# A change to a kernel

A Trainium2 kernel in Tile for eight cores. Each change is traced through the code before it is run; then its result is given, and at the end why.

## The inputs

From the reference program:

~~~python
kernel_name = 'mk_flamingo_gated_d1_seqx_r4_15c073'
~~~

The reference program's inputs, by name, type and shape, before any split over the cores:

~~~text
x: bfloat16 [4, 1024, 256]
ctx_1024: bfloat16 [4, 77, 256]
fside_1xSxS2_0: bfloat16 [1, 1024, 77]
g_xattn: bfloat16 [1]
g_ffn: bfloat16 [1]
L0_xattn_W1: bfloat16 [256, 256]
L0_xattn_b1: bfloat16 [256]
L0_xattn_W2: bfloat16 [256, 256]
L0_xattn_b2: bfloat16 [256]
L0_ffn_router_w: bfloat16 [256, 8]
L0_ffn_router_b: bfloat16 [8]
L0_ffn_w1: bfloat16 [8, 256, 2048]
L0_ffn_w2: bfloat16 [8, 1024, 256]
~~~

## The kernel

This version passes the check below.

~~~python
import concourse.bass as bass
from concourse import mybir, dve_ops
from concourse.libnrt import PhysicalAddress, get_dma_mask_from_physical, logical_to_physical_core_id
BF = mybir.dt.bfloat16
F32 = mybir.dt.float32
F16 = mybir.dt.float16
I16 = mybir.dt.int16
ALU = mybir.AluOpType
ACTF = mybir.ActivationFunctionType
AX = mybir.AxisListType
ENG = mybir.EngineType
BIG = 3.3895313892515355e38
GROUPS = [list(range(8))]
def input_shard_spec():
    return {
        "x": (("core_a", "core_b"), "hbm", None),
        "ctx_1024": (("core_a", "core_b"), None, None),
        "fside_1xSxS2_0": (None, "hbm", None),
    }
def kernel(tc, ins, outs):
    nc = tc.nc
    V, S, G, T = nc.vector, nc.scalar, nc.gpsimd, nc.tensor
    w1_d, w2_d = ins["L0_ffn_w1"], ins["L0_ffn_w2"]
    with tc.sbuf_pool(name="sb", bufs=1) as sb:
        def mk(name, shape, dt=F32, **k):
            return sb.tile(shape, dt, name=name, **k)
        fin = mk("fin", [128, 4, 256], BF)
        every = mk("every", [128, 8, 4, 256], BF)
        x2 = mk("x2", [128, 4, 256])
        x2n = mk("x2n", [128, 4, 256], BF)
        coef2 = mk("coef2", [128, 4])
        P = mk("P", [128, 4, 512], BF)
        PT = mk("PT", [128, 4, 4, 128], BF)
        yc = mk("yc", [128, 3 * 576], BF)
        idb = mk("idb", [128, 128], BF)
        ones = mk("ones", [128, 128], BF)
        gt = mk("gt", [128, 2])
        with tc.manual_schedule(engines={ENG.PE, ENG.DVE, ENG.Activation, ENG.Pool, ENG.SP}):
            body(tc, nc, V, S, G, T, ins, mk, sb, w1_d, w2_d, fin, x2, x2n, coef2, P, PT, yc, idb, ones, gt)
        ov = outs[0].rearrange("b (h p c) d -> p (b h) c d", h=2, c=4)
        with tc.collective(replica_groups=GROUPS, shared_outs=[every[:]], sems=4) as cc:
            for arm in tc.SwitchCoreId([ENG.Pool, ENG.SP, ENG.Activation], n=128):
                r = arm.logical % 8
                base = arm.logical - r
                phys = [logical_to_physical_core_id(base + q) for q in range(8)]
                if r != 0:
                    pa = PhysicalAddress.from_phys(phys[0], node_id=arm.pa.node_id)
                    mask = get_dma_mask_from_physical(phys[r], phys[0])
                    for c in range(4):
                        cc.remote_dma(every[:, r, c, :], fin[:, c, :], remote_sem=cc.sems[c], pid=pa.pnc, routing_id=pa.rid, dma_engine_mask=mask)
                else:
                    cc.wait_entry_barrier(synchronizes=[every[:]])
                    inc = sum(bin(get_dma_mask_from_physical(phys[q], phys[0])).count("1") for q in range(1, 8))
                    nc.scalar.dma_start(out=ov[:, 0], in_=fin[:])
                    for c in range(4):
                        cc.wait_inc(cc.sems[c], inc, acquire=[every[:, 1:8, c, :]])
                        eng = nc.sync if c % 2 == 0 else nc.scalar
                        eng.dma_start(out=ov[:, 1:8, c, :], in_=every[:, 1:8, c, :])
def body(tc, nc, V, S, G, T, ins, mk, sb, w1_d, w2_d, fin, x2, x2n, coef2, P, PT, yc, idb, ones, gt):
    x_d, ctx_d, mask_d = ins["x"], ins["ctx_1024"], ins["fside_1xSxS2_0"]
    cxx = mk("cxx", [77, 264], BF)
    W1 = mk("W1", [128, 2, 256], BF)
    W2 = mk("W2", [128, 2, 256], BF)
    x = mk("x", [128, 4, 256], BF)
    mask = mk("mask", [128, 4, 77], BF)
    brow = mk("brow", [1, 512], BF)
    Rw = mk("Rw", [128, 2, 8], BF)
    rowc = mk("rowc", [1, 10], BF)
    ctx = cxx[:, 0:256]
    S.preload_act_table_set("natural_log_exp_and_others")
    nc.sync.dma_start(out=ctx, in_=ctx_d[0])
    nc.scalar.dma_start(out=W1[:], in_=ins["L0_xattn_W1"].rearrange("(k p) d -> p k d", p=128))
    nc.sync.dma_start(out=W2[:], in_=ins["L0_xattn_W2"].rearrange("(k p) d -> p k d", p=128))
    nc.scalar.dma_start(out=x[:], in_=x_d[0].rearrange("(p c) d -> p c d", c=4))
    nc.sync.dma_start(out=brow[:, 0:256], in_=ins["L0_xattn_b1"].rearrange("(o e) -> o e", o=1))
    nc.sync.dma_start(out=brow[:, 256:512], in_=ins["L0_xattn_b2"].rearrange("(o e) -> o e", o=1))
    nc.scalar.dma_start(out=mask[:], in_=mask_d[0].rearrange("(p c) d -> p c d", c=4))
    nc.scalar.dma_start(out=Rw[:], in_=ins["L0_ffn_router_w"].rearrange("(k p) e -> p k e", p=128))
    zz = mk("zz", [128, 256], BF)
    xsb = mk("xsb", [128, 1536], BF)
    tri = mk("tri", [128, 128], BF)
    iot = mk("iot", [128, 512], F16)
    epsc = mk("epsc", [128, 1])
    segm = mk("segm", [128, 4, 8])
    ec = mk("ec", [128, 33], BF)
    V.memset(zz[:], 0.0)
    V.memset(ones[:], 1.0)
    V.memset(epsc[:], 1e-5)
    V.memset(segm[:], 1.0)
    V.memset(segm[:, :, 0:1], 0.0)
    V.memset(ec[:, 0:1], 0.0)
    V.memset(xsb[:, 1024:1536], 0.0)
    G.affine_select(out=idb[:], in_=ones[:], pattern=[[-1, 128]], compare_op=ALU.is_equal, fill=0.0, base=0, channel_multiplier=1)
    G.dma_start(out=rowc[:, 0:8], in_=ins["L0_ffn_router_b"].rearrange("(o e) -> o e", o=1))
    G.dma_start(out=rowc[:, 8:9], in_=ins["g_xattn"].rearrange("(o e) -> o e", o=1))
    G.dma_start(out=rowc[:, 9:10], in_=ins["g_ffn"].rearrange("(o e) -> o e", o=1))
    G.affine_select(out=tri[:], in_=ones[:], pattern=[[1, 128]], compare_op=ALU.is_gt, fill=0.0, base=0, channel_multiplier=-1)
    G.iota(iot[:], pattern=[[1, 512]], base=0, channel_multiplier=0, allow_small_or_imprecise_dtypes=True)
    w1 = [mk(f"w1_{e}", [128, 2, 2048], BF) for e in range(8)]
    w2 = [mk(f"w2_{e}", [128, 8, 256], BF) for e in range(8)]
    for e in range(8):
        nc.sync.dma_start(out=w1[e][:], in_=w1_d[e].rearrange("(k p) h -> p k h", p=128))
        nc.sync.dma_start(out=w2[e][:], in_=w2_d[e].rearrange("(f p) d -> p f d", p=128))
    with tc.psum_pool(name="psA", bufs=1) as pA:
        def pt(name):
            return pA.tile([128, 4, 128], BF, name=name, tag="t", bufs=2)
        def ptf(name):
            return pA.tile([128, 512], F32, name=name, tag="t", bufs=2)
        def pm(name):
            return pA.tile([128, 512], F32, name=name, tag="m", bufs=2)
        def mm(out, l, r, start=False, stop=True):
            T.matmul(out, l, r, start=start, stop=stop, skip_group_check=True)
        t_c = pt("t_c")
        m_h = pm("m_h")
        av = [pA.tile([128, 512], F32, name=f"av{c}") for c in range(4)]
        ex, cb, sm, tb = av[0][:, 272:274], av[0][:, 280:357], av[1][:, 272:320], av[2]
        def warm(n, dst=None):
            dst = av[3][:, 0:256] if dst is None else dst
            for _ in range(n):
                mm(dst, zz[:, 0:128], zz[:], start=True)
        warm(13)
        ctxT = mk("ctxT", [128, 2, 77], BF)
        W1T = mk("W1T", [128, 2, 256], BF)
        W2T = mk("W2T", [128, 2, 256], BF)
        for k in range(2):
            T.transpose(t_c[:, k, 0:77], cxx[:, k * 128:(k + 1) * 128], idb[0:77, 0:77])
        S.copy(ctxT[:], t_c[:, 0:2, 0:77])
        for W, WT, eng in ((W1, W1T, V.tensor_copy), (W2, W2T, S.copy)):
            t = pt("t_w")
            for k in range(2):
                for o in range(2):
                    T.transpose(t[:, k * 2 + o, :], W[:, o, k * 128:(k + 1) * 128], idb[:])
            eng(WT[:].rearrange("p k d -> p (k d)"), t[:].rearrange("p a b -> p (a b)"))
        warm(2)
        def split(name, m, scale=None):
            hi, lo = mk(name + "h", [128, 2, 77], BF), mk(name + "l", [128, 2, 77], BF)
            src = m[:, 0:154].rearrange("p (k n) -> p k n", k=2)
            if scale is None:
                S.copy(hi[:], src)
                V.tensor_tensor(lo[:], src, hi[:], ALU.subtract)
            else:
                S.activation(hi[:], src, ACTF.Copy, scale=scale)
                V.scalar_tensor_tensor(lo[:], src, scale, hi[:], ALU.mult, ALU.subtract)
            return hi, lo
        def part(m, w, r, start=False, stop=False):
            for o in range(2):
                for k in range(2):
                    mm(m[:, o * 77:(o + 1) * 77], w[:, k, o * 128:(o + 1) * 128], r[:, k, :], start=start and o == 0 and k == 0, stop=stop and k == 1)
        def bias(m, lo):
            for o in range(2):
                mm(m[:, o * 77:(o + 1) * 77], brow[0:1, lo + o * 128:lo + (o + 1) * 128], ones[0:1, 0:77], stop=False)
        part(m_h, W1T, ctxT, start=True)
        bias(m_h, 0)
        for o in range(2):
            for k in range(2):
                mm(ex[:, o:o + 1], W1T[:, k, o * 128:(o + 1) * 128], ones[:, 0:1], start=(k == 0 and o == 0), stop=(k == 1))
        hh, hl = split("h", m_h)
        nm1 = mk("nm1", [128, 2])
        W1f = mk("W1f", [128, 2, 256])
        W1h = mk("W1h", [128, 2, 256], BF)
        W1l = mk("W1l", [128, 2, 256], BF)
        S.activation(nm1[:], ex, ACTF.Copy, scale=-1.0 / 256)
        for o in range(2):
            G.tensor_scalar(W1f[:, o, :], W1[:, o, :], nm1[:, o:o + 1], None, ALU.add)
        xT = mk("xT", [128, 2, 4, 128], BF)
        bb = mk("bb", [128, 4, 128], BF)
        for j in range(4):
            mm(tb[:, j * 128:(j + 1) * 128], brow[0:1, j * 128:(j + 1) * 128], ones[0:1, :], start=True)
        tx = []
        for k in range(2):
            t = pt("t_x")
            for c in range(4):
                T.transpose(t[:, c, :], x[:, c, k * 128:(k + 1) * 128], idb[:])
            tx.append(t)
            if k == 0:
                m_kp = pm("m_kp")
                part(m_kp, W2T, hh, start=True)
                bias(m_kp, 256)
                part(m_kp, W2T, hl, stop=True)
        S.copy(bb[:].rearrange("p a b -> p (a b)"), tb[:])
        st = mk("st", [128, 4, 6])
        mv = mk("mv", [128, 4, 2])
        V.bn_stats(st[:, 0, :], x[:, 0, :])
        V.bn_stats(st[:, 1, :], x[:, 1, :])
        warm(1)
        kph, kpl = split("kp", m_kp, 1.0 / 16)
        for o in range(2):
            S.activation(W1h[:, o, :], W1[:, o, :], ACTF.Identity, bias=nm1[:, o:o + 1])
        V.tensor_copy(xT[:, 0], tx[0][:])
        m_u = pm("m_u")
        part(m_u, W2, kph, start=True)
        part(m_u, W2, kpl, stop=True)
        for o in range(2):
            mm(cb, bb[:, 2 + o, :], kph[:, o, :], start=(o == 0), stop=False)
        for o in range(2):
            mm(cb, bb[:, 2 + o, :], kpl[:, o, :], stop=False)
        mm(sm[:, 0:10], ones[0:1, :], rowc[:], start=True)
        for k in range(2):
            mm(sm[:, 16:24], ones[:], Rw[:, k, :], stop=(k == 1))
        warm(1)
        uh, ul = split("u", m_u)
        S.copy(xT[:, 1], tx[1][:])
        G.tensor_tensor(W1l[:], W1f[:], W1h[:], ALU.subtract)
        V.bn_stats(st[:, 2, :], x[:, 2, :])
        V.bn_stats(st[:, 3, :], x[:, 3, :])
        m_M = pm("m_M")
        for o in range(2):
            mm(cb, bb[:, o, :], uh[:, o, :], stop=False)
        part(m_M, W1h, uh, start=True)
        for o in range(2):
            mm(cb, bb[:, o, :], ul[:, o, :], stop=(o == 1))
        part(m_M, W1h, ul)
        part(m_M, W1l, uh, stop=True)
        lnv = mk("lnv", [128, 4])
        nrs = mk("nrs", [128, 4])
        std = mk("std", [128, 4, 1])
        for c in range(4):
            V.bn_aggr(mv[:, c, :], st[:, c, :])
        S.activation(lnv[:], mv[:, :, 1], ACTF.Ln, bias=epsc[:])
        S.activation(std[:, :, 0], lnv[:], ACTF.Exp, scale=0.5)
        ms = mk("ms", [128, 4, 77])
        mc = mk("mc", [128, 4, 77])
        G.tensor_tensor(ms[:], mask[:], std[:].to_broadcast([128, 4, 77]), ALU.mult)
        warm(2)
        mh, ml = split("M", m_M)
        S.activation(nrs[:], lnv[:], ACTF.Exp, scale=-0.5)
        for c in range(4):
            V.scalar_tensor_tensor(mc[:, c, :], cb, std[:, c, :], ms[:, c, :], ALU.mult, ALU.add)
        V.tensor_scalar(nrs[:], nrs[:], -1.0, None, ALU.mult)
        sps = pm("m_s")
        spv = sps[:, 0:308].rearrange("p (c n) -> p c n", c=4)
        for c in range(4):
            for k in range(2):
                mm(spv[:, c, :], xT[:, k, c, :], mh[:, k, :], start=(k == 0 and c == 0), stop=False)
        for c in range(4):
            for k in range(2):
                mm(spv[:, c, :], xT[:, k, c, :], ml[:, k, :], stop=(k == 1))
        Rp = mk("Rp", [128, 2, 8])
        Rh = mk("Rh", [128, 2, 8], BF)
        Rl = mk("Rl", [128, 2, 8], BF)
        crl = mk("crl", [77, 8], BF)
        rbs = mk("rbs", [128, 1, 8])
        gq = mk("gq", [128, 2])
        sc = mk("sc", [128, 4, 77])
        nmx = mk("nmx", [128, 4])
        pe = mk("pe", [128, 4, 77])
        ssum = mk("ssum", [128, 4])
        for c in range(4):
            V.custom_op(dve_ops.TENSOR_TENSOR_REDUCE_ADD_MIN, out=sc[:, c, :], in0=spv[:, c, :], in1=mc[:, c, :],
                        s0=BIG, s1=nrs[:, c:c + 1], accum_out=nmx[:, c:c + 1])
            S.activation(pe[:, c, :], sc[:, c, :], ACTF.Exp, scale=-1.0, bias=nmx[:, c:c + 1], accum_out=ssum[:, c:c + 1])
        for k in range(2):
            V.scalar_tensor_tensor(Rp[:, k, :], sm[:, 16:24], -1.0 / 256, Rw[:, k, :], ALU.mult, ALU.add)
        V.tensor_scalar(gq[:], sm[:, 8:10], 40.0, -40.0, ALU.min, ALU.max)
        V.tensor_copy(Rh[:], Rp[:])
        V.tensor_copy(rbs[:, 0, :], sm[:, 0:8])
        V.tensor_tensor(Rl[:], Rp[:], Rh[:], ALU.subtract)
        S.activation(gq[:], gq[:], ACTF.Exp, scale=-2.0)
        for c in range(4):
            mm(av[c][:, 0:256], idb[:], x[:, c, :], start=True, stop=False)
        cr = ptf("cr")
        for k in range(2):
            mm(cr[0:77, 0:8], ctxT[:, k, :], Rh[:, k, :], start=(k == 0), stop=False)
            mm(cr[0:77, 0:8], ctxT[:, k, :], Rl[:, k, :], stop=(k == 1))
        zt = pm("m_z")
        zv = zt[:, 0:32].rearrange("p (c e) -> p c e", c=4)
        for c in range(4):
            for k in range(2):
                mm(zv[:, c, :], xT[:, k, c, :], Rh[:, k, :], start=(k == 0 and c == 0), stop=False)
                mm(zv[:, c, :], xT[:, k, c, :], Rl[:, k, :], stop=False)
        S.copy(cxx[:, 256:264], cr[0:77, 0:8])
        rcs = mk("rcs", [128, 4, 1])
        rg = mk("rg", [128, 4, 1])
        V.reciprocal(rcs[:, :, 0], ssum[:])
        V.tensor_scalar(gt[:], gq[:], 1.0, None, ALU.add)
        V.tensor_scalar(gq[:], gq[:], -1.0, 1.0, ALU.mult, ALU.add)
        V.reciprocal(gt[:], gt[:])
        V.tensor_tensor(gt[:], gt[:], gq[:], ALU.mult)
        V.tensor_tensor(crl[:], cr[0:77, 0:8], cxx[:, 256:264], ALU.subtract)
        ph = mk("ph", [128, 4, 77], BF)
        pl = mk("pl", [128, 4, 77], BF)
        phT = mk("phT", [77, 4, 128], BF)
        plT = mk("plT", [77, 4, 128], BF)
        th, tl = pt("t_h"), pt("t_l")
        for q in range(2):
            cs = slice(2 * q, 2 * q + 2)
            V.scalar_tensor_tensor(ph[:, cs, :], pe[:, cs, :], gt[:, 0:1], rcs[:, cs, :].to_broadcast([128, 2, 77]), ALU.mult, ALU.mult)
            if q == 0:
                V.tensor_scalar(rg[:, :, 0], rcs[:, :, 0], gt[:, 0:1], None, ALU.mult)
            for c in range(2 * q, 2 * q + 2):
                V.scalar_tensor_tensor(pl[:, c, :], pe[:, c, :], rg[:, c, :], ph[:, c, :], ALU.mult, ALU.subtract)
            for c in range(2 * q, 2 * q + 2):
                T.transpose(th[0:77, c, :], ph[:, c, :], idb[:])
            S.copy(phT[:, cs, :], th[0:77, cs, :])
            for c in range(2 * q, 2 * q + 2):
                T.transpose(tl[0:77, c, :], pl[:, c, :], idb[:])
            if q == 0:
                S.copy(plT[:, cs, :], tl[0:77, cs, :])
            else:
                V.tensor_copy(plT[:, cs, :], tl[0:77, cs, :])
        st2 = mk("st2", [128, 4, 6])
        mv2 = mk("mv2", [128, 4, 2])
        for c in range(4):
            mm(av[c][:, 0:256], phT[:, c, :], cxx[:, 0:256], stop=False)
            mm(av[c][:, 0:256], plT[:, c, :], cxx[:, 0:256])
            mm(zv[:, c, :], phT[:, c, :], cxx[:, 256:264], stop=False)
            mm(zv[:, c, :], plT[:, c, :], cxx[:, 256:264], stop=False)
            mm(zv[:, c, :], phT[:, c, :], crl[:])
            V.bn_stats(st2[:, c, :], av[c][:, 0:256])
        for c in range(4):
            V.bn_aggr(mv2[:, c, :], st2[:, c, :])
        rs2 = mk("rs2", [128, 4, 1])
        nmr = mk("nmr", [128, 4])
        S.activation(rs2[:, :, 0], mv2[:, :, 1], ACTF.Ln, bias=epsc[:])
        S.activation(rs2[:, :, 0], rs2[:, :, 0], ACTF.Exp, scale=-0.5)
        dmy = ptf("dmy")
        warm(12, dmy[:, 0:256])
        lg = mk("lg", [128, 4, 8])
        lm = mk("lm", [128, 4, 1])
        eq = mk("eq", [128, 4, 8])
        cu = mk("cu", [128, 4, 8])
        oh = mk("oh", [128, 8, 4], BF)
        ge = mk("ge", [128, 4, 8])
        gs = mk("gs", [128, 4])
        V.tensor_tensor(lg[:], zv, rs2[:].to_broadcast([128, 4, 8]), ALU.mult)
        V.scalar_tensor_tensor(nmr[:], mv2[:, :, 0], -1.0, rs2[:, :, 0], ALU.mult, ALU.mult)
        V.tensor_tensor(lg[:], lg[:], rbs[:].to_broadcast([128, 4, 8]), ALU.add)
        V.tensor_reduce(out=lm[:, :, 0], in_=lg[:], axis=AX.X, op=ALU.max)
        for c in range(4):
            S.activation(x2n[:, c, :], av[c][:, 0:256], ACTF.Identity, bias=nmr[:, c:c + 1], scale=rs2[:, c, :])
        V.tensor_tensor(eq[:], lg[:], lm[:].to_broadcast([128, 4, 8]), ALU.is_equal)
        V.tensor_tensor_scan(cu[:].rearrange("p c e -> p (c e)"), segm[:].rearrange("p c e -> p (c e)"), eq[:].rearrange("p c e -> p (c e)"), 0.0, ALU.mult, ALU.add)
        V.scalar_tensor_tensor(oh[:].rearrange("p e c -> p c e"), cu[:], 1.0, eq[:], ALU.is_equal, ALU.mult)
        ohf = oh[:].rearrange("p e c -> p (e c)")
        V.tensor_tensor_scan(ec[:, 1:33], ones[:, 0:32], ohf, 0.0, ALU.mult, ALU.add)
        V.tensor_tensor(ge[:], lg[:], lm[:].to_broadcast([128, 4, 8]), ALU.subtract)
        cnt = ptf("cnt")
        mm(cnt[:, 0:32], tri[:], ohf, start=True, stop=False)
        mm(cnt[:, 0:32], ones[:], ec[:, 0:32])
        mm(cnt[:, 64:97], ones[:], ec[:])
        warm(3, dmy[:, 0:256])
        slo = mk("slo", [128, 8, 4])
        slot = mk("slot", [128, 4])
        V.tensor_tensor(slo[:], cnt[:, 0:32].rearrange("p (e c) -> p e c", e=8), oh[:], ALU.mult)
        V.tensor_reduce(out=slot[:], in_=slo[:].rearrange("p e c -> p c e"), axis=AX.X, op=ALU.add)
        for c in range(4):
            V.tensor_scalar(P[:, c, :], iot[:], slot[:, c:c + 1], None, ALU.is_equal)
        bss = mk("bss", [1, 36])
        S.copy(bss[:, 0:33], cnt[0:1, 64:97])
        S.activation(ge[:], ge[:], ACTF.Exp)
        for c in range(4):
            S.copy(x2[:, c, :], av[c][:, 0:256])
        S.preload_act_table_set("silu_and_others")
        io = mk("io", [1, 24], I16)
        nn = mk("nn", [1, 8])
        big = mk("big", [1, 1], mybir.dt.int32)
        b4 = bss[:].rearrange("p (e c) -> p e c", c=4)
        G.tensor_tensor(nn[:], b4[:, 1:9, 0], b4[:, 0:8, 0], ALU.subtract)
        G.tensor_scalar(io[:, 16:24], nn[:], 1.0, None, ALU.max)
        V.tensor_reduce(out=big[:], in_=nn[:], axis=AX.X, op=ALU.max)
        G.tensor_copy(io[:, 0:8], b4[:, 0:8, 0])
        G.tensor_scalar(io[:, 8:16], b4[:, 0:8, 0], 511.0, None, ALU.min)
    def regs(eng, nm, lo):
        r = [eng.alloc_register(f"{nm}{i}") for i in range(8)]
        eng.load(r, io[0:1, lo:lo + 8])
        return r
    def shp(eng, nr, base, second):
        sr = [eng.shape_register(base + i) for i in range(8)]
        for i in range(0, 8, 4):
            eng.move_shape(sr[i:i + 4], [[(1, nr[j])] + second for j in range(i, i + 4)])
        return sr
    why = "prefix sums of 512 one-hot tokens lie in range"
    xr = [mk(f"xr{e}", [128, 2, 512], BF) for e in range(8)]
    with tc.psum_pool(name="psB", bufs=1, reuse_waits="tile") as pB:
        xs = pB.tile([128, 2, 512], F32, name="xs")
        for k in range(2):
            for c in range(4):
                T.matmul(xs[:, k, :], x2n[:, c, k * 128:(k + 1) * 128], P[:, c, :], start=(c == 0), stop=(c == 3), skip_group_check=True)
        S.copy(xsb[:, 0:512], xs[:, 0, :])
        S.copy(xsb[:, 512:768], xs[:, 1, 0:256])
        V.tensor_copy(xsb[:, 768:1024], xs[:, 1, 256:512])
    nT = regs(T, "nT", 16)
    nS = regs(S, "nS", 16)
    nV = regs(V, "nV", 16)
    oC = regs(V, "oC", 8)
    oV = regs(V, "oV", 0)
    shT = shp(T, nT, 0, [])
    shV = shp(V, nV, 0, [])
    shV2 = shp(V, nV, 8, [(512, 2)])
    shV3 = shp(V, nV, 16, [(576, 2)])
    oC = [nc.s_assert_within(V.snap(r), 0, 511, skip_runtime_bounds_check_because=why) for r in oC]
    oV = [nc.s_assert_within(V.snap(r), 0, 512, skip_runtime_bounds_check_because=why) for r in oV]
    nbig = nc.values_load(big[0:1, 0:1], engines=[ENG.PE, ENG.DVE, ENG.Activation], min_val=0, max_val=512, skip_runtime_bounds_check_because=why)
    semx = [tc.alloc_semaphore(f"semx{e}") for e in range(8)]
    semy = tc.alloc_semaphore("semy")
    def fetch(e):
        with tc.tile_critical(done={(semx[e], 1): [xsb, xr[e]]}):
            V.custom_op(
                dve_ops.TENSOR_SCALAR_MUL_SAT,
                out=xr[e][:].shape_from_register(shV2[e]),
                in0=xsb[:, bass.ds(oC[e], 1024)].rearrange("p (k n) -> p k n", k=2).shape_from_register(shV2[e]),
                s0=1.0, s1=1.0, imm2=BIG,
            ).then_inc(semx[e], 1)
    def store(e, y, sh, n):
        with tc.tile_critical(done={(semy, 1): [y, yc]}):
            V.custom_op(
                dve_ops.TENSOR_SCALAR_MUL_SAT,
                out=yc[:, bass.ds(oV[e], 1152)].rearrange("p (k n) -> p k n", k=2)[:, :, 0:n].shape_from_register(shV3[e]),
                in0=y[:].shape_from_register(sh[e]),
                s0=1.0, s1=1.0, imm2=BIG,
            ).then_inc(semy, 1)
    def experts(F, cap):
        tg = f"{cap}"
        yb = 2
        with tc.psum_pool(name="psC" + tg, bufs=1, reuse_waits="tile") as pC:
            shS = shp(S, nS, 0, [] if F == 1 else [(cap, F)])
            shY = shV2 if F == 1 else shp(V, nV, 24, [(cap, 2)])
            nu = 8 // F
            units = [(e, f) for e in range(8) for f in range(nu)]
            hs, yt = {}, {}
            def first(u):
                e, fu = units[u]
                sh = shT[e]
                a = pC.tile([128, F, cap], F32, name="a" + tg, tag="ag", bufs=8 - 4 // F)
                g = pC.tile([128, F, cap], F32, name="g" + tg, tag="ag", bufs=8 - 4 // F)
                for dst, base in ((a, 0), (g, 1024)):
                    for j in range(F):
                        col = base + (fu * F + j) * 128
                        for k in range(2):
                            T.matmul(dst[:, j, :].shape_from_register(sh), w1[e][:, k, col:col + 128], xr[e][:, k, 0:cap].shape_from_register(sh), start=(k == 0), stop=(k == 1))
                sl = sb.tile([128, F, cap], BF, name="sl" + tg, tag="sl", bufs=3)
                h = sb.tile([128, F, cap], BF, name="h" + tg, tag="h", bufs=3)
                q = (lambda t: t[:, 0, :]) if F == 1 else (lambda t: t[:])
                S.activation(q(sl).shape_from_register(shS[e]), q(a).shape_from_register(shS[e]), ACTF.Silu)
                for j in range(F):
                    V.custom_op(dve_ops.TENSOR_MUL_SAT, out=h[:, j, :].shape_from_register(shV[e]), in0=g[:, j, :].shape_from_register(shV[e]),
                                in1=sl[:, j, :].shape_from_register(shV[e]), s0=BIG, s1=-BIG)
                hs[u] = h
            def second(u):
                e, fu = units[u]
                sh = shT[e]
                if fu == 0:
                    yt[e] = pC.tile([128, 2, cap], F32, name="y" + tg, tag="y", bufs=2)
                y = yt[e]
                for j in range(F):
                    for dk in range(2):
                        f = fu * F + j
                        T.matmul(y[:, dk, :].shape_from_register(sh), w2[e][:, f, dk * 128:(dk + 1) * 128], hs[u][:, j, :].shape_from_register(sh),
                                 start=(f == 0 and (dk == 0 or F == 1)), stop=(f == 7), skip_group_check=True)
                if fu == nu - 1:
                    store(e, y, shY, cap)
            fetch(0)
            LA = 2
            N = len(units)
            for u in range(N + LA):
                if u < N:
                    first(u)
                    if units[u][1] == 0 and units[u][0] < 7:
                        fetch(units[u][0] + 1)
                if u >= LA:
                    second(u - LA)
                if u in (2 * nu + 2, 3 * nu + 2, 4 * nu + 2, 5 * nu + 2):
                    b = (u - 2 * nu - 2) // nu
                    t = pC.tile([128, 4, 128], BF, name="ptp" + tg, tag="ag", bufs=8 - 4 // F)
                    for c in range(4):
                        T.transpose(t[:, c, :], P[:, c, b * 128:(b + 1) * 128], idb[:])
                    V.tensor_copy(PT[:, b], t[:])
    with tc.If(nbig > 256) as cond:
        experts(1, 512)
    with cond.Else():
        experts(2, 256)
    V.tensor_reduce(out=gs[:], in_=ge[:], axis=AX.X, op=ALU.add)
    V.reciprocal(coef2[:], gs[:])
    V.tensor_scalar(coef2[:], coef2[:], gt[:, 1:2], None, ALU.mult)
    with tc.psum_pool(name="psD", bufs=1, reuse_waits="tile") as pD:
        ys = mk("ys", [128, 4, 256], BF)
        yT = [pD.tile([128, 2, 256], BF, name=f"yT{q}") for q in range(2)]
        for b in range(4):
            for dk in range(2):
                T.transpose(yT[b // 2][:, b % 2, dk * 128:(dk + 1) * 128], yc[:, dk * 576 + b * 128:dk * 576 + (b + 1) * 128], idb[:])
        S.copy(ys[:, 0:2, :], yT[0][:])
        V.tensor_copy(ys[:, 2:4, :], yT[1][:])
        for c in range(4):
            o = pD.tile([128, 256], F32, name="o", tag="o", bufs=4)
            for b in range(4):
                T.matmul(o[:], PT[:, b, c, :], ys[:, b, :], start=(b == 0), stop=(b == 3))
            V.scalar_tensor_tensor(fin[:, c, :], o[:], coef2[:, c:c + 1], x2[:, c, :], ALU.mult, ALU.add)
~~~

## The check

Each version is built for the chip and then run in the instruction-level simulator with its race detector on. The run must end, and the outputs must be finite and agree with the reference within bounds. A version can fail by a data race, a semaphore race, a deadlock, NaN or inf, wrong values, a read of memory that it has not written, or a refusal by the build. The simulator fills memory that was never written with NaN and refuses most reads of bytes that still belong to an earlier tile. Tile gives a tile its slot at its first write; tiles of one tag take their slots in the order in which the code first writes them, while other ready work may be reordered; a deadlock over slots is found when the kernel is built. The race detector takes semaphore waits and drains, with what follows from them, as order. Queue order serves between TensorE's matmuls and transposes, except in the row-tile case below; on another engine it does not order a compute instruction's write after an earlier compute instruction's read, whatever the distance. It also counts as data races, when nothing orders them, two engines on one PSUM bank and 32-partition quadrant, reads included; two matmuls from different row tiles of one tiling mode into one bank and quadrant; and two Pool instructions in which different Q7 cores both read or both write the same 16 partitions, the cores being counted from each operand's start partition. A wait on an engine's compute instruction covers its earlier compute instructions. Most reads of SBUF or PSUM bytes last written under another tensor's name are refused, padding included.

## Change 1, to the kernel above

~~~diff
--- before.py
+++ after.py
@@ -76,8 +76,9 @@
     nc.sync.dma_start(out=brow[:, 256:512], in_=ins["L0_xattn_b2"].rearrange("(o e) -> o e", o=1))
     nc.scalar.dma_start(out=mask[:], in_=mask_d[0].rearrange("(p c) d -> p c d", c=4))
     nc.scalar.dma_start(out=Rw[:], in_=ins["L0_ffn_router_w"].rearrange("(k p) e -> p k e", p=128))
+    consts = {e: {v: e.to_reg(v) for v in vs} for e, vs in ((T, (1,)), (S, (1, 2, 256)), (V, (1, 2, 256, 512, 576)))}
     zz = mk("zz", [128, 256], BF)
-    xsb = mk("xsb", [128, 1536], BF)
+    xsb = mk("xsb", [128, 3 * 576], BF)
     tri = mk("tri", [128, 128], BF)
     iot = mk("iot", [128, 512], F16)
     epsc = mk("epsc", [128, 1])
@@ -89,7 +90,8 @@
     V.memset(segm[:], 1.0)
     V.memset(segm[:, :, 0:1], 0.0)
     V.memset(ec[:, 0:1], 0.0)
-    V.memset(xsb[:, 1024:1536], 0.0)
+    V.memset(xsb[:, 512:576], 0.0)
+    V.memset(xsb[:, 1088:1728], 0.0)
     G.affine_select(out=idb[:], in_=ones[:], pattern=[[-1, 128]], compare_op=ALU.is_equal, fill=0.0, base=0, channel_multiplier=1)
     G.dma_start(out=rowc[:, 0:8], in_=ins["L0_ffn_router_b"].rearrange("(o e) -> o e", o=1))
     G.dma_start(out=rowc[:, 8:9], in_=ins["g_xattn"].rearrange("(o e) -> o e", o=1))
@@ -154,14 +156,18 @@
         for o in range(2):
             for k in range(2):
                 mm(ex[:, o:o + 1], W1T[:, k, o * 128:(o + 1) * 128], ones[:, 0:1], start=(k == 0 and o == 0), stop=(k == 1))
+        st = mk("st", [128, 4, 6])
+        mv = mk("mv", [128, 4, 2])
+        V.bn_stats(st[:, 0, :], x[:, 0, :])
         hh, hl = split("h", m_h)
         nm1 = mk("nm1", [128, 2])
-        W1f = mk("W1f", [128, 2, 256])
         W1h = mk("W1h", [128, 2, 256], BF)
         W1l = mk("W1l", [128, 2, 256], BF)
         S.activation(nm1[:], ex, ACTF.Copy, scale=-1.0 / 256)
         for o in range(2):
-            G.tensor_scalar(W1f[:, o, :], W1[:, o, :], nm1[:, o:o + 1], None, ALU.add)
+            S.activation(W1h[:, o, :], W1[:, o, :], ACTF.Identity, bias=nm1[:, o:o + 1])
+        def w1lo(o):
+            V.scalar_tensor_tensor(W1l[:, o, :], W1[:, o, :], nm1[:, o:o + 1], W1h[:, o, :], ALU.add, ALU.subtract)
         xT = mk("xT", [128, 2, 4, 128], BF)
         bb = mk("bb", [128, 4, 128], BF)
         for j in range(4):
@@ -177,56 +183,48 @@
                 part(m_kp, W2T, hh, start=True)
                 bias(m_kp, 256)
                 part(m_kp, W2T, hl, stop=True)
-        S.copy(bb[:].rearrange("p a b -> p (a b)"), tb[:])
-        st = mk("st", [128, 4, 6])
-        mv = mk("mv", [128, 4, 2])
-        V.bn_stats(st[:, 0, :], x[:, 0, :])
-        V.bn_stats(st[:, 1, :], x[:, 1, :])
-        warm(1)
+        for c in range(1, 4):
+            V.bn_stats(st[:, c, :], x[:, c, :])
+        warm(2)
         kph, kpl = split("kp", m_kp, 1.0 / 16)
-        for o in range(2):
-            S.activation(W1h[:, o, :], W1[:, o, :], ACTF.Identity, bias=nm1[:, o:o + 1])
-        V.tensor_copy(xT[:, 0], tx[0][:])
+        S.copy(xT[:, 0], tx[0][:])
+        for c in range(4):
+            V.bn_aggr(mv[:, c, :], st[:, c, :])
+        w1lo(0)
         m_u = pm("m_u")
         part(m_u, W2, kph, start=True)
         part(m_u, W2, kpl, stop=True)
-        for o in range(2):
-            mm(cb, bb[:, 2 + o, :], kph[:, o, :], start=(o == 0), stop=False)
-        for o in range(2):
-            mm(cb, bb[:, 2 + o, :], kpl[:, o, :], stop=False)
         mm(sm[:, 0:10], ones[0:1, :], rowc[:], start=True)
         for k in range(2):
             mm(sm[:, 16:24], ones[:], Rw[:, k, :], stop=(k == 1))
-        warm(1)
+        warm(2)
         uh, ul = split("u", m_u)
-        S.copy(xT[:, 1], tx[1][:])
-        G.tensor_tensor(W1l[:], W1f[:], W1h[:], ALU.subtract)
-        V.bn_stats(st[:, 2, :], x[:, 2, :])
-        V.bn_stats(st[:, 3, :], x[:, 3, :])
+        w1lo(1)
+        V.tensor_copy(xT[:, 1], tx[1][:])
+        S.copy(bb[:].rearrange("p a b -> p (a b)"), tb[:])
         m_M = pm("m_M")
-        for o in range(2):
-            mm(cb, bb[:, o, :], uh[:, o, :], stop=False)
         part(m_M, W1h, uh, start=True)
-        for o in range(2):
-            mm(cb, bb[:, o, :], ul[:, o, :], stop=(o == 1))
         part(m_M, W1h, ul)
         part(m_M, W1l, uh, stop=True)
+        terms = [(bb[:, 2 + o, :], t_[:, o, :]) for t_ in (kph, kpl) for o in range(2)]
+        terms += [(bb[:, o, :], t_[:, o, :]) for t_ in (uh, ul) for o in range(2)]
+        for i, (l, r) in enumerate(terms):
+            mm(cb, l, r, start=(i == 0), stop=(i == 7))
         lnv = mk("lnv", [128, 4])
         nrs = mk("nrs", [128, 4])
         std = mk("std", [128, 4, 1])
-        for c in range(4):
-            V.bn_aggr(mv[:, c, :], st[:, c, :])
+        mh, ml = split("M", m_M)
         S.activation(lnv[:], mv[:, :, 1], ACTF.Ln, bias=epsc[:])
         S.activation(std[:, :, 0], lnv[:], ACTF.Exp, scale=0.5)
+        S.activation(nrs[:], lnv[:], ACTF.Exp, scale=-0.5)
+        smb = mk("smb", [128, 32])
+        S.copy(smb[:, 0:24], sm[:, 0:24])
         ms = mk("ms", [128, 4, 77])
         mc = mk("mc", [128, 4, 77])
         G.tensor_tensor(ms[:], mask[:], std[:].to_broadcast([128, 4, 77]), ALU.mult)
-        warm(2)
-        mh, ml = split("M", m_M)
-        S.activation(nrs[:], lnv[:], ACTF.Exp, scale=-0.5)
+        G.tensor_scalar(nrs[:], nrs[:], -1.0, None, ALU.mult)
         for c in range(4):
             V.scalar_tensor_tensor(mc[:, c, :], cb, std[:, c, :], ms[:, c, :], ALU.mult, ALU.add)
-        V.tensor_scalar(nrs[:], nrs[:], -1.0, None, ALU.mult)
         sps = pm("m_s")
         spv = sps[:, 0:308].rearrange("p (c n) -> p c n", c=4)
         for c in range(4):
@@ -239,49 +237,54 @@
         Rh = mk("Rh", [128, 2, 8], BF)
         Rl = mk("Rl", [128, 2, 8], BF)
         crl = mk("crl", [77, 8], BF)
-        rbs = mk("rbs", [128, 1, 8])
         gq = mk("gq", [128, 2])
         sc = mk("sc", [128, 4, 77])
         nmx = mk("nmx", [128, 4])
         pe = mk("pe", [128, 4, 77])
         ssum = mk("ssum", [128, 4])
+        rbs = smb[:, 0:8].rearrange("p (o e) -> p o e", o=1)
+        G.tensor_scalar(gq[:], smb[:, 8:10], 40.0, -40.0, ALU.min, ALU.max)
+        G.tensor_scalar(smb[:, 16:24], smb[:, 16:24], -1.0 / 256, None, ALU.mult)
+        for k in range(2):
+            G.tensor_tensor(Rp[:, k, :], smb[:, 16:24], Rw[:, k, :], ALU.add)
+        G.tensor_copy(Rh[:], Rp[:])
+        G.tensor_tensor(Rl[:], Rp[:], Rh[:], ALU.subtract)
+        S.activation(gq[:], gq[:], ACTF.Exp, scale=-2.0)
         for c in range(4):
             V.custom_op(dve_ops.TENSOR_TENSOR_REDUCE_ADD_MIN, out=sc[:, c, :], in0=spv[:, c, :], in1=mc[:, c, :],
                         s0=BIG, s1=nrs[:, c:c + 1], accum_out=nmx[:, c:c + 1])
-            S.activation(pe[:, c, :], sc[:, c, :], ACTF.Exp, scale=-1.0, bias=nmx[:, c:c + 1], accum_out=ssum[:, c:c + 1])
-        for k in range(2):
-            V.scalar_tensor_tensor(Rp[:, k, :], sm[:, 16:24], -1.0 / 256, Rw[:, k, :], ALU.mult, ALU.add)
-        V.tensor_scalar(gq[:], sm[:, 8:10], 40.0, -40.0, ALU.min, ALU.max)
-        V.tensor_copy(Rh[:], Rp[:])
-        V.tensor_copy(rbs[:, 0, :], sm[:, 0:8])
-        V.tensor_tensor(Rl[:], Rp[:], Rh[:], ALU.subtract)
-        S.activation(gq[:], gq[:], ACTF.Exp, scale=-2.0)
-        for c in range(4):
-            mm(av[c][:, 0:256], idb[:], x[:, c, :], start=True, stop=False)
         cr = ptf("cr")
         for k in range(2):
             mm(cr[0:77, 0:8], ctxT[:, k, :], Rh[:, k, :], start=(k == 0), stop=False)
             mm(cr[0:77, 0:8], ctxT[:, k, :], Rl[:, k, :], stop=(k == 1))
+        for c in range(4):
+            S.activation(pe[:, c, :], sc[:, c, :], ACTF.Exp, scale=-1.0, bias=nmx[:, c:c + 1], accum_out=ssum[:, c:c + 1])
+            if c == 0:
+                S.copy(cxx[:, 256:264], cr[0:77, 0:8])
+        V.tensor_tensor(crl[:], cr[0:77, 0:8], cxx[:, 256:264], ALU.subtract)
+        warm(6)
+        for c in range(4):
+            mm(av[c][:, 0:256], idb[:], x[:, c, :], start=True, stop=False)
         zt = pm("m_z")
         zv = zt[:, 0:32].rearrange("p (c e) -> p c e", c=4)
         for c in range(4):
             for k in range(2):
                 mm(zv[:, c, :], xT[:, k, c, :], Rh[:, k, :], start=(k == 0 and c == 0), stop=False)
                 mm(zv[:, c, :], xT[:, k, c, :], Rl[:, k, :], stop=False)
-        S.copy(cxx[:, 256:264], cr[0:77, 0:8])
         rcs = mk("rcs", [128, 4, 1])
         rg = mk("rg", [128, 4, 1])
-        V.reciprocal(rcs[:, :, 0], ssum[:])
         V.tensor_scalar(gt[:], gq[:], 1.0, None, ALU.add)
         V.tensor_scalar(gq[:], gq[:], -1.0, 1.0, ALU.mult, ALU.add)
         V.reciprocal(gt[:], gt[:])
         V.tensor_tensor(gt[:], gt[:], gq[:], ALU.mult)
-        V.tensor_tensor(crl[:], cr[0:77, 0:8], cxx[:, 256:264], ALU.subtract)
+        V.reciprocal(rcs[:, :, 0], ssum[:])
         ph = mk("ph", [128, 4, 77], BF)
         pl = mk("pl", [128, 4, 77], BF)
         phT = mk("phT", [77, 4, 128], BF)
         plT = mk("plT", [77, 4, 128], BF)
         th, tl = pt("t_h"), pt("t_l")
+        dmz = pm("dmz")
+        warm(6, dmz[:, 0:256])
         for q in range(2):
             cs = slice(2 * q, 2 * q + 2)
             V.scalar_tensor_tensor(ph[:, cs, :], pe[:, cs, :], gt[:, 0:1], rcs[:, cs, :].to_broadcast([128, 2, 77]), ALU.mult, ALU.mult)
@@ -324,7 +327,7 @@
         gs = mk("gs", [128, 4])
         V.tensor_tensor(lg[:], zv, rs2[:].to_broadcast([128, 4, 8]), ALU.mult)
         V.scalar_tensor_tensor(nmr[:], mv2[:, :, 0], -1.0, rs2[:, :, 0], ALU.mult, ALU.mult)
-        V.tensor_tensor(lg[:], lg[:], rbs[:].to_broadcast([128, 4, 8]), ALU.add)
+        V.tensor_tensor(lg[:], lg[:], rbs.to_broadcast([128, 4, 8]), ALU.add)
         V.tensor_reduce(out=lm[:, :, 0], in_=lg[:], axis=AX.X, op=ALU.max)
         for c in range(4):
             S.activation(x2n[:, c, :], av[c][:, 0:256], ACTF.Identity, bias=nmr[:, c:c + 1], scale=rs2[:, c, :])
@@ -339,56 +342,52 @@
         mm(cnt[:, 0:32], ones[:], ec[:, 0:32])
         mm(cnt[:, 64:97], ones[:], ec[:])
         warm(3, dmy[:, 0:256])
+        bss = mk("bss", [1, 36])
+        nn = mk("nn", [1, 8])
+        big = mk("big", [1, 1], mybir.dt.int32)
+        b4 = bss[:].rearrange("p (e c) -> p e c", c=4)
+        S.copy(bss[:, 0:33], cnt[0:1, 64:97])
+        G.tensor_tensor(nn[:], b4[:, 1:9, 0], b4[:, 0:8, 0], ALU.subtract)
         slo = mk("slo", [128, 8, 4])
         slot = mk("slot", [128, 4])
         V.tensor_tensor(slo[:], cnt[:, 0:32].rearrange("p (e c) -> p e c", e=8), oh[:], ALU.mult)
         V.tensor_reduce(out=slot[:], in_=slo[:].rearrange("p e c -> p c e"), axis=AX.X, op=ALU.add)
         for c in range(4):
             V.tensor_scalar(P[:, c, :], iot[:], slot[:, c:c + 1], None, ALU.is_equal)
-        bss = mk("bss", [1, 36])
-        S.copy(bss[:, 0:33], cnt[0:1, 64:97])
+            if c == 2:
+                V.tensor_reduce(out=big[:], in_=nn[:], axis=AX.X, op=ALU.max)
         S.activation(ge[:], ge[:], ACTF.Exp)
-        for c in range(4):
-            S.copy(x2[:, c, :], av[c][:, 0:256])
         S.preload_act_table_set("silu_and_others")
         io = mk("io", [1, 24], I16)
-        nn = mk("nn", [1, 8])
-        big = mk("big", [1, 1], mybir.dt.int32)
-        b4 = bss[:].rearrange("p (e c) -> p e c", c=4)
-        G.tensor_tensor(nn[:], b4[:, 1:9, 0], b4[:, 0:8, 0], ALU.subtract)
         G.tensor_scalar(io[:, 16:24], nn[:], 1.0, None, ALU.max)
-        V.tensor_reduce(out=big[:], in_=nn[:], axis=AX.X, op=ALU.max)
         G.tensor_copy(io[:, 0:8], b4[:, 0:8, 0])
-        G.tensor_scalar(io[:, 8:16], b4[:, 0:8, 0], 511.0, None, ALU.min)
+        for k in range(2):
+            xs = pm(f"xs{k}")
+            for c in range(4):
+                mm(xs[:], x2n[:, c, k * 128:(k + 1) * 128], P[:, c, :], start=(c == 0), stop=(c == 3))
+            S.copy(xsb[:, k * 576:k * 576 + 512], xs[:])
+            for c in range(k, k + 1 + 2 * k):
+                S.copy(x2[:, c, :], av[c][:, 0:256])
+        warm(10, dmy[:, 0:256])
     def regs(eng, nm, lo):
         r = [eng.alloc_register(f"{nm}{i}") for i in range(8)]
         eng.load(r, io[0:1, lo:lo + 8])
         return r
-    def shp(eng, nr, base, second):
+    def shp(eng, nr, base, stride=None):
+        cv = consts[eng]
         sr = [eng.shape_register(base + i) for i in range(8)]
         for i in range(0, 8, 4):
-            eng.move_shape(sr[i:i + 4], [[(1, nr[j])] + second for j in range(i, i + 4)])
+            eng.move_shape(sr[i:i + 4], [[(cv[1], nr[j])] + ([(cv[stride], cv[2])] if stride else []) for j in range(i, i + 4)])
         return sr
     why = "prefix sums of 512 one-hot tokens lie in range"
-    xr = [mk(f"xr{e}", [128, 2, 512], BF) for e in range(8)]
-    with tc.psum_pool(name="psB", bufs=1, reuse_waits="tile") as pB:
-        xs = pB.tile([128, 2, 512], F32, name="xs")
-        for k in range(2):
-            for c in range(4):
-                T.matmul(xs[:, k, :], x2n[:, c, k * 128:(k + 1) * 128], P[:, c, :], start=(c == 0), stop=(c == 3), skip_group_check=True)
-        S.copy(xsb[:, 0:512], xs[:, 0, :])
-        S.copy(xsb[:, 512:768], xs[:, 1, 0:256])
-        V.tensor_copy(xsb[:, 768:1024], xs[:, 1, 256:512])
+    xr = [mk(f"xr{e}", [128, 2, 576], BF) for e in range(8)]
     nT = regs(T, "nT", 16)
     nS = regs(S, "nS", 16)
     nV = regs(V, "nV", 16)
-    oC = regs(V, "oC", 8)
     oV = regs(V, "oV", 0)
-    shT = shp(T, nT, 0, [])
-    shV = shp(V, nV, 0, [])
-    shV2 = shp(V, nV, 8, [(512, 2)])
-    shV3 = shp(V, nV, 16, [(576, 2)])
-    oC = [nc.s_assert_within(V.snap(r), 0, 511, skip_runtime_bounds_check_because=why) for r in oC]
+    shT = shp(T, nT, 0)
+    shV = shp(V, nV, 0)
+    shV3 = shp(V, nV, 8, 576)
     oV = [nc.s_assert_within(V.snap(r), 0, 512, skip_runtime_bounds_check_because=why) for r in oV]
     nbig = nc.values_load(big[0:1, 0:1], engines=[ENG.PE, ENG.DVE, ENG.Activation], min_val=0, max_val=512, skip_runtime_bounds_check_because=why)
     semx = [tc.alloc_semaphore(f"semx{e}") for e in range(8)]
@@ -397,8 +396,8 @@
         with tc.tile_critical(done={(semx[e], 1): [xsb, xr[e]]}):
             V.custom_op(
                 dve_ops.TENSOR_SCALAR_MUL_SAT,
-                out=xr[e][:].shape_from_register(shV2[e]),
-                in0=xsb[:, bass.ds(oC[e], 1024)].rearrange("p (k n) -> p k n", k=2).shape_from_register(shV2[e]),
+                out=xr[e][:].shape_from_register(shV3[e]),
+                in0=xsb[:, bass.ds(oV[e], 1152)].rearrange("p (k n) -> p k n", k=2).shape_from_register(shV3[e]),
                 s0=1.0, s1=1.0, imm2=BIG,
             ).then_inc(semx[e], 1)
     def store(e, y, sh, n):
@@ -413,8 +412,8 @@
         tg = f"{cap}"
         yb = 2
         with tc.psum_pool(name="psC" + tg, bufs=1, reuse_waits="tile") as pC:
-            shS = shp(S, nS, 0, [] if F == 1 else [(cap, F)])
-            shY = shV2 if F == 1 else shp(V, nV, 24, [(cap, 2)])
+            shS = shp(S, nS, 0, None if F == 1 else cap)
+            shY = shp(V, nV, 16, cap)
             nu = 8 // F
             units = [(e, f) for e in range(8) for f in range(nu)]
             hs, yt = {}, {}
~~~

### Trace

1. Hunks in order.
 - `consts`: constant registers on T, S and V. `xsb` grows to 1728 columns, with memsets on 512:576 and 1088:1728.
 - `st[:,0]` moves up. `W1f` goes, `W1h` moves up, and `W1l` is now made on V by `w1lo`.
 - `bn_stats`/`bn_aggr`, the `xT` copies and the `bb` copy are reordered. The `cb` matmuls become one group of eight in av[0].
 - New `smb` [128,32], filled by `S.copy(smb[:, 0:24], sm[:, 0:24])` from av[1]. Router and gate arithmetic moves from V to Pool.
 - `cr` and `crl` move up. New tile `dmz` takes tag "m".
 - `bss`, `nn` and `big` move up. `xs` becomes `xs0`/`xs1` in tag "m", and psB goes.
 - `shp` takes a stride, `oC` and `shV2` go, `xr` becomes [128,2,576], and `fetch` uses `oV` and `shV3`.

2. `xsb`. The copies write k=0 at 0:512 and k=1 at 576:1088; the memsets write 512:576 and 1088:1728. All 1728 columns are therefore written. `fetch` takes a window at oV of 1152 columns; at the largest oV, 512, it ends at 1664, below 1728. With n=1 there it reads columns 512 and 1088, both zeros. At oV=0, n=512 it reads 0:512 and 576:1088, exactly the two halves. Closed.

3. Does `xr` agree with its shape register? `shV3` holds (1,n),(576,2); the output tile has row 576 per k, and the matmuls read `xr[e][:, k, 0:cap]` with the same n. Shape slots on V are 0..7 for `shV`, 8..15 for `shV3`, 16..23 for `shY`. Strides used on V are 576, 512 and 256, all keys of its dict; S uses 256 only for F=2; T uses only 1. No key is missing.

4. `w1lo`: `W1` and `W1h` in bf16 SBUF, scalar `nm1` from SBUF; result W1+nm1-W1h. Its operands start at partition 0, so the quadrant rule is met. `W1h` is written by S before the first call. The arithmetic matches the former Pool path.

5. `cb` group in av[0]: the first matmul starts with `start=(i == 0)`, clearing the bank's bits. `ex` shares that bank, but `nm1` was read from it long before, and the `kph`, `kpl`, `uh`, `ul` operands all exist by then. Eight terms are the former eight. `bb` is copied from av[2] before the group, and nothing writes av[2] between the `tb` matmuls and that copy. Closed.

6. Tag "t", bufs 2: t_c, t_w, t_w, t_x, t_x, cr, t_h, t_l, dmy, cnt. `cr` needs the first t_x, freed by `S.copy(xT[:, 0], ...)`; t_h needs the second, freed by the V copy; t_l needs `cr`, freed after `crl`, which now comes earlier. dmy and cnt follow t_h and t_l, and dmy stays live for `warm(10, ...)` while cnt holds the other slot. No cycle.

7. Tag "m", bufs 2: m_h, m_kp, m_u, m_M, m_s, m_z, dmz, xs0, xs1. m_z takes m_M's slot after `split("M", ...)`; dmz takes m_s's after the four custom ops. xs0 can use dmz's slot, and xs1 the slot of m_z, freed by the `lg` multiply, or of xs0 after its copy. Everything awaited lies earlier in code. Banks: 2+2+4 = 8. Closed.

8. Pool operands: `smb`, `Rw`, `Rp`, `Rh`, `Rl`, `nrs`, `gq`, `mask`, `nn` are all SBUF, so the Trainium skill's ban on Pool reaching PSUM is respected. The added Pool operands start at partition 0, so cores stay on their own partitions. `x2`: k=0 copies c=0, and k=1 copies range(1,4), so all four chunks are written.

9. Who writes each column of `sm[:, 0:24]`? `sm` is `av[1][:, 272:320]`. The writers printed are `mm(sm[:, 0:10], ones[0:1, :], rowc[:], start=True)` and `mm(sm[:, 16:24], ones[:], Rw[:, k, :], ...)`, hence av[1] columns 272:282 and 288:296. The copy reads 272:296. Columns 282:288 (sm columns 10..15) remain to be accounted for.

10. Does any earlier instruction fill av[1] columns 282:288? `warm` without a destination writes av[3][:, 0:256]; `tb` is av[2]; `ex` and `cb` are av[0]. The residual `mm(av[c][:, 0:256], idb[:], ...)` comes later and stops at column 256. The start flag does not help: the Trainium skill's PSUM page states that first_mm clears the bits over the bank, not the data, and only the output's columns are written. Nor does any earlier pool hold this bank. So six fp32 columns on 128 partitions are read without ever having been written.

11. Is the result used? Later reads take `smb[:, 0:8]`, `smb[:, 8:10]` and `smb[:, 16:24]`; columns 10:16 are never consumed, so no output would carry the NaN. The former code read only `sm[:, 16:24]`, `sm[:, 8:10]` and `sm[:, 0:8]`, never the gap. The check, however, counts the read itself as a failure, and it happens on every schedule and on every core.

12. Remaining places: `bss[:, 0:33]` reads cnt 64:97, all written by the 33-column matmul; `b4[:, 1:9, 0]` ends at column 32, written. `big` is reduced from `nn` after Pool writes it. Nothing else is found.

13. Weighing: slots, shape registers and window bounds close. The copy over the gap at sm columns 10..15 is certain on every schedule and comes early, before the softmax. The forecast is a refusal of an unwritten PSUM read. The NaN filler could instead be reported as NaN on the way, and a pass is possible only if a plain copy of unused filler is tolerated.

Verdict before the run: it reads memory that it has not written, or goes out of bounds (chance of passing: 17 in 100).

### Result

The version read memory that it had not written, or went out of bounds.

~~~text
concourse.bass_interp.WorkerFailure: Worker process crashed during simulation: 1 (exit code 1), 2 (exit code 1), 3 (exit code 1), 4 (exit code 1), 5 (exit code 1), 6 (exit code 1), 7 (exit code 1), 8 (exit code 1)
Worker 1 raised RuntimeError: Attempt to read data for psum tensor av1_204 (id: 4) accessed memory that's partially uninitialized
(The other workers' errors are in this exception's `raised`, and on stderr.)
~~~

## Trying a fix

Steps 9 and 10 already found this fault: `av1_204` in the message is av[1], and the partially uninitialized read is `S.copy(smb[:, 0:24], sm[:, 0:24])` over unwritten `sm` columns 10 to 15, bank columns 282:288. Copying only 0:10 and 16:24 supplies every value used later.

~~~diff
--- before.py
+++ after.py
@@ -219,5 +219,6 @@
         S.activation(nrs[:], lnv[:], ACTF.Exp, scale=-0.5)
         smb = mk("smb", [128, 32])
-        S.copy(smb[:, 0:24], sm[:, 0:24])
+        S.copy(smb[:, 0:10], sm[:, 0:10])
+        S.copy(smb[:, 16:24], sm[:, 16:24])
         ms = mk("ms", [128, 4, 77])
         mc = mk("mc", [128, 4, 77])
~~~

The two copies read exactly the 10 and 8 columns that the matmuls write, and every later reader of `smb` takes 0:8, 8:10 or 16:24. No space or slot is added, only one ScalarE instruction. The stop came before the softmax, so a later fault in the moved `xs` tiles, the shape registers or the wider `fetch` window could still show; the trace closed those places. Chance of passing: 86 in 100.

The patched version passed the check.

The pass confirms that the split copy cures the read: the six unwritten columns are no longer touched, and nothing later in the simulated run was refused. The patched version was not run on a chip. The cost is one more ScalarE instruction; no order between engines and no part of the change is given up. Another place to mend would be to write the six `sm` columns before the single copy.

## Why change 1 failed

The rule that decides the case is the check's own: a plain copy's read of memory that the version has not written is a failure, whether or not the value is used. Before the change, VectorE read the three written ranges of `sm` directly, so the gap was never touched.

On a chip (not run) the copy would carry stale values into `smb` columns 10 to 15. The code reads only `smb[:, 0:8]`, `smb[:, 8:10]` and `smb[:, 16:24]`, so no output would change; only the checker objects.

The trace in hindsight. The forecast was right, and steps 9 and 10 decided it.

The result settles step 13's doubt about whether filler that nobody uses is tolerated: the read alone was refused. The patched version differs from the failing one only in that copy and passed, which fits the other closed steps.

To carry over. When several narrow reads of a tile, in PSUM or SBUF, are merged into one wide copy, list the columns each earlier instruction writes and check that the copied range has no hole, even one whose copied values are never used.
